# A change to a kernel

A Trainium2 kernel in raw Bass. Each change is traced through the code before it is run; then its result is given, and at the end why.

## The inputs

The reference program's inputs, by name, type and shape:

~~~text
x: float32 [4, 256, 256]
ctx_512: float32 [4, 256, 64]
L0_xattn_W0: float32 [8, 64, 32]
L0_xattn_a_self0: float32 [8, 32]
L0_xattn_a_neigh0: float32 [8, 32]
L0_xattn_b0: float32 [8, 32]
L0_xattn_W1: float32 [8, 256, 32]
L0_xattn_a_self1: float32 [8, 32]
L0_xattn_a_neigh1: float32 [8, 32]
L0_xattn_b1: float32 [8, 32]
L0_ffn_gate_w: float32 [16, 256]
L0_ffn_w_gate: float32 [16, 256, 176]
L0_ffn_w_up: float32 [16, 256, 176]
L0_ffn_w_down: float32 [16, 176, 256]
L0_ffn_sw_gate: float32 [256, 352]
L0_ffn_sw_up: float32 [256, 352]
L0_ffn_sw_down: float32 [352, 256]
L1_xattn_Wq: float32 [2048, 256]
L1_xattn_w_kc_q: float32 [16, 128, 192]
L1_xattn_w_kc_kv: float32 [16, 128, 64]
L1_xattn_W_qr: float32 [16, 192, 64]
L1_xattn_W_kr: float32 [16, 64, 64]
L1_xattn_Wo: float32 [256, 2048]
L1_ffn_w13: float32 [1408, 256]
L1_ffn_w2: float32 [256, 704]
L1_ffn_norm_w: float32 [704]
~~~

## The kernel

This version passes the check below. Parts that the changes do not touch are left out, as marked.

~~~python
from contextlib import ExitStack
import numpy as np
import concourse.bass as bass
from concourse import mybir
F32 = mybir.dt.float32
F16 = mybir.dt.float16
BF16 = mybir.dt.bfloat16
U32 = mybir.dt.uint32
ALU = mybir.AluOpType
ACT = mybir.ActivationFunctionType
AX_X = mybir.AxisListType.X
P = 128
B, S, D = 4, 256, 256
T = B * S
NT = T // P
TB = S // P
KT = D // P
CD = 64
GH, GO = 8, 32
E, TOPK, IE, CAP = 16, 4, 176, 128
IS = 352
AH, AK, AQ, AR = 16, 128, 192, 64
# ... lines 23 to 29 left out
PAIRS = HEADS // 2
# ... lines 31 to 38 stand in the diff
        early.setdefault(2 * q + 6, []).append(("back", q))
    for k in range(1, 2 * B):
        if k > 1:
            late.setdefault(4 * k - 5, []).append(("rows", k))
# ... lines 43 to 48 left out
    for u in range(PAIRS + TAIL):
        names += early.get(u, []) + late.get(u, [])
    return early, late, {w: n + 1 for n, w in enumerate(names)}
EARLY, LATE, MIX = mix_order()
# ... lines 53 to 64 stand in the diff
FB = ((0, 1, 5), (2, 3, 4))
FIRST = {14: 0, 16: 1, 22: 2, 24: 3, 28: 4, 30: 5}
def build(nc, a, out):
    ctx = ExitStack()
    with ctx:
        def sb(name, shape, dt=F32):
            return ctx.enter_context(nc.sbuf_tensor(name, shape, dt))
        def sem(name):
            return ctx.enter_context(nc.semaphore(name))
        bank = [ctx.enter_context(nc.psum_tensor(f"bank{i}", [P, 512], F32)) for i in range(8)]
        X = sb("X", [P, NT, D])
        ident = sb("ident", [P, P])
# ... lines 77 to 85 left out
        Pw = sb("Pw", [P, AH // 2, D])
        work = sb("work", [P, 19200])
        place = [0]
        def at(shape, rows=P, dt=F32):
            n = int(np.prod(shape)) * (1 if dt is F32 else 0.5)
            lo = place[0]
            place[0] += int(n)
            assert place[0] <= 19200, place[0]
            x = work[0:rows, lo:place[0]]
            x = x if dt is F32 else x.bitcast(dt)
            names = "abcd"[:len(shape)]
            return x.rearrange(f"p ({' '.join(names)}) -> p {' '.join(names)}", **dict(zip(names[1:], shape[1:])))
# ... lines 98 to 138 left out
        identf = sb("identf", [P, P], F16)
        ccol = sb("ccol", [P, 1])
        ccolh = sb("ccolh", [P, 1])
# ... lines 142 to 151 left out
        wq = arena[:, 0:4096].rearrange("p (h d) -> p h d", h=AH)
        wo = arena[:, 4096:8192].rearrange("p (h d) -> p h d", h=AH)
        kcqT = arena[0:96, 8192:12288].rearrange("p (t n) -> p t n", t=2)
        qrT = arena[0:AR, 12288:15360].rearrange("p (h q) -> p h q", h=AH)
        krT = arena[0:AR, 15360:16384].rearrange("p (h c) -> p h c", h=AH)
        kckv = arena[:, 16384:17408].rearrange("p (h c) -> p h c", h=AH)
        xg = at([E, XW])
        junk = at([2, 512], dt=F16)
        cumT = at([T], E, F16)
        early3 = Nw[:, :, :].rearrange("p a c -> p (a c)")
        sgs = early3[:, 0:512]
        smid = early3[:, 512:2048].rearrange("p (i c) -> p i c", i=3)
        IH = IE // 2
        xgT = sb("xgT", [P, 2, KT * CAP])
        esg = sb("esg", [P, 2, IE])
        emid = sb("emid", [P, 2, IE])
        emidT = sb("emidT", [IH, 2, 2 * CAP])
        eoS = sb("eoS", [P, 4, D])
        zeros = eoS[:, 0, :]
        upperf = eoS[:, 1, 0:P]
# ... lines 172 to 184 stand in the diff
        swd = sw[:, 2 * KT * IS:2 * KT * IS + 3 * D].rearrange("p (k n) -> p k n", k=3)
# ... lines 186 to 197 left out
        kvr = sb("kvr", [P, NT, 2, CD])
# ... lines 199 to 205 left out
        kT2 = work[:, spare + 4096:spare + 5120].rearrange("p (b s) -> p b s", b=B)
# ... lines 207 to 258 left out
        ld_wq = sem("ld_wq")
        ld_wo = sem("ld_wo")
# ... lines 261 to 306 left out
        n_evac = sem("n_evac")
        p_mm = sem("p_mm")
        p_evac = sem("p_evac")
# ... lines 310 to 314 left out
        cum_mm = sem("cum_mm")
        cumT_ready = sem("cumT_ready")
        ct_mm = sem("ct_mm")
        cnt_dve = sem("cnt_dve")
        cnt_act = sem("cnt_act")
        idx_ready = sem("idx_ready")
# ... lines 321 to 323 left out
        xgT_ready = sem("xgT_ready")
        emidT_mm = sem("emidT_mm")
        emidT_ready = sem("emidT_ready")
        shg_mm = sem("shg_mm")
        shs_ready = sem("shs_ready")
        shm_ready = sem("shm_ready")
        shd_mm = sem("shd_mm")
        shd_add = sem("shd_add")
# ... lines 332 to 334 left out
        exd_mm = sem("exd_mm")
        exo_ready = sem("exo_ready")
        kvr_ready = sem("kvr_ready")
        kvT_mm = sem("kvT_mm")
        kvT_ready = sem("kvT_ready")
# ... lines 340 to 343 left out
        l2_T_evac = sem("l2_T_evac")
# ... lines 345 to 378 left out
        pool_step = sem("pool_step")
# ... lines 380 to 386 stand in the diff
        def _(sp):
# ... lines 388 to 390 left out
            def load_rows(g):
                sp.dma_start(X[:, g * TB:(g + 1) * TB, :], rows_of[:, g * TB:(g + 1) * TB, :]).then_inc(ld_rows[g], 16)
            sp.dma_start(ident[:, :], a["ident"]).then_inc(ld_ident, 16)
# ... lines 394 to 406 left out
            sp.dma_start(swd[0:IS - 2 * P, 2, :], a["swd"][2 * P:IS, :]).then_inc(ld_ffn0, 16)
# ... lines 408 to 411 left out
            sp.dma_start(krT, a["krT"].rearrange("r (h c) -> r h c", h=AH)).then_inc(ld_attn, 16)
# ... lines 413 to 426 stand in the diff
                for t in range(NT + 1):
                    sp.dma_start(y[t * P:(t + 1) * P, :], zeros).then_inc(st_z, 16)
            def load_split(c):
                if c < 4:
                    k, u = divmod(c, 2)
                    dst, src = wst[:, c % 2, :], a["w13T"][k * P:(k + 1) * P, u * HID:(u + 1) * HID]
                else:
                    m = min(P, HID - (c - 4) * P)
                    dst, src = wst[0:m, c % 2, 0:D], a["w2T"][(c - 4) * P:(c - 4) * P + m, :]
                if c >= 2:
                    sp.wait_ge(wst_free, c - 1)
                sp.dma_start(dst, src).then_inc(ld_w13[c % 2], 16)
# ... lines 439 to 445 stand in the diff
                             ).then_inc(st_x, 16)
# ... lines 447 to 468 stand in the diff
                for i in range(2):
                    sp.dma_start(ysb[i][:, b * TB:(b + 1) * TB, :],
                                 ysum[i][b * S:(b + 1) * S, :].rearrange("(t p) d -> p t d", p=P)).then_inc(ld_rows[b], 16)
            sp.wait_ge(n_evac, 4)
            sp.wait_ge(p_evac, 4)
# ... lines 474 to 481 left out
        def _(pe):
# ... lines 483 to 626 left out
            def shared_in(n, what):
                wt, bk = (swg, GB[n]) if what == "gate" else (swu, UB[n])
# ... lines 629 to 637 stand in the diff
                    pe.wait_ge(e_done, HEADS)
                pe.wait_ge(mix_evac, MIX["normed", 2 * c + 1])
                for k in range(KT):
                    mm = pe.matmul(bank[bk][0:m, :], wt[:, k, i * P:i * P + m], xlnT[:, k, c * 512:(c + 1) * 512],
# ... lines 642 to 658 left out
            for u in range(-2, PAIRS + TAIL):
# ... lines 660 to 672 left out
                if u in AHEAD:
                    what, n = AHEAD[u]
# ... lines 675 to 687 stand in the diff
# ... lines 688 to 695 left out
            def cum_transposes():
                pe.wait_ge(cum_ready, 1)
                cb = bank[5][:, :].bitcast(F16)
                for t in range(NT):
                    mm = pe.transpose(cb[0:E, t * P:(t + 1) * P], cumh[:, t, :], identf[:, :])
# ... lines 701 to 712 stand in the diff
                    shared_in(n, what)
                elif what == "down":
                    shared_down(n)
                elif what == "rank":
                    rank_sums()
                elif what == "cum":
                    cum_transposes()
                else:
# ... lines 721 to 736 stand in the diff
                    mm = pe.matmul(bank[e % 2][:, 0:2 * IE], xgT[:, e % 2, k * CAP:(k + 1) * CAP], wgu[slot(e)][:, k, :],
                                   start=k == 0, stop=k == 1)
# ... lines 739 to 761 stand in the diff
# ... lines 762 to 765 left out
                if 2 <= s <= E + 1:
# ... lines 767 to 772 stand in the diff
            shared_in(5, "gate")
            shared_in(5, "up")
# ... lines 775 to 783 left out
            pe.wait_ge(shd_add, NT)
            for q in range(4):
                pe.wait_ge(cT_evac, q + 1)
                for j in (2 * q, 2 * q + 1):
                    for t in range(2):
                        c = (j % 2 * 2 + t) * P
# ... lines 790 to 795 stand in the diff
                for j in range(4 * q, 4 * q + 4):
                    for h in (2 * j, 2 * j + 1):
                        for t in range(2):
                            mm = pe.matmul(bank[2 + q][h % 2 * CD:(h % 2 + 1) * CD, j % 4 * P:(j % 4 + 1) * P],
# ... lines 800 to 807 left out
            pe.wait_ge(ld_wq, 16)
            for q in range(4):
                pe.wait_ge(c_evac, 4)
                pe.wait_ge(d_evac, q // 2 + 1)
                for h in range(4 * q, 4 * q + 4):
                    mm = pe.matmul(bank[q][h % 2 * CD:(h % 2 + 1) * CD, h % 4 // 2 * D:(h % 4 // 2 + 1) * D],
# ... lines 814 to 828 stand in the diff
                    for t in range(2):
# ... lines 830 to 839 stand in the diff
                    pe.wait_ge(f_q1T, 2)
                for k in range(KT):
                    for t in range(TB):
                        c = k * S + t * P
                        mm = pe.transpose(bank[7][:, c:c + P], xln[:, t, k * P:(k + 1) * P], ident[:, :])
# ... lines 845 to 850 stand in the diff
                                   start=k == 0, stop=k == 1)
# ... lines 852 to 857 stand in the diff
# ... lines 858 to 865 left out
            def att_scores(g):
                b, j = divmod(g, AH // 2)
                pe.wait_ge(q_evac, QUERY[b, j] + 1)
                for t in range(TB):
                    for h in range(2):
# ... lines 871 to 876 stand in the diff
                                       skip_group_check=True)
                        if t == 1:
# ... lines 879 to 884 stand in the diff
                for m in range(TB):
                    for h in range(2):
                        mm = pe.matmul(bank[4][h * CD:(h + 1) * CD, 0:S], kvr[:, b * TB + m, 0, :],
                                       ET2[:, g % 2, h, m, :], start=m == 0, stop=m == 1,
                                       tile_position=(0, h * CD))
# ... lines 890 to 895 stand in the diff
                for t in range(TB):
                    for j in range(AH // 2):
# ... lines 898 to 914 stand in the diff
            def ff_in_transposes(n):
                pe.wait_ge(f_q1, n + 1)
                pe.wait_ge(f_q1T, n)
                if n < 6:
                    pe.wait_ge(l2_T_evac, min(n // 2 + 3, B))
# ... lines 920 to 926 left out
            def ff_in(n):
                bk = FB[n % 2]
# ... lines 929 to 951 left out
            def ff_back_transposes(n):
                pe.wait_ge(f_t2, n + 1)
                pe.wait_ge(q_evac, STEPS + 1)
                pe.wait_ge(f_q1T, {2: 7}.get(n, 6 if n < 2 else NT))
# ... lines 956 to 970 left out
            for g in range(STEPS):
# ... lines 972 to 974 left out
                if g + 2 < STEPS:
                    att_queries(*divmod(g + 2, AH // 2))
                if g % 8 == 5 and g // 8 + 1 < B:
# ... lines 978 to 983 stand in the diff
# ... lines 984 to 1001 left out
        def _(act):
# ... lines 1003 to 1011 left out
            def mix_taken(what, dst, src):
                act.wait_ge(mix_mm, MIX[what])
                act.activation(dst, src, ACT.Copy).then_inc(mix_evac, 1)
            def hi_part(k):
# ... lines 1016 to 1018 left out
                act.activation(hi[:, :], bank[5][:, 0:S], ACT.Copy).then_inc(hi_ready, 1)
                act.activation(left[:, :], bank[5][:, 0:S], ACT.Copy).then_inc(mix_evac, 1)
            def fold(i):
                act.wait_ge(x_mm, i + 1)
                act.activation(bank[XB[i % 4]][:, :], bank[XB[i % 4]][:, :], ACT.Relu, scale=-0.8).then_inc(folded, 1)
# ... lines 1024 to 1043 left out
            def elu_below(k):
                act.wait_ge(y_exp, k + 1)
                act.activation(Ee[:, k % 2, :, :], Ee[:, k % 2, :, :], ACT.Relu, bias=ones32[:, 0:1],
                               scale=-1.0).then_inc(elu_step, 1)
            act.wait_ge(wa_mm, 1)
            act.activation(wrow[0][:, 0, :], bank[0][0:CD, 0:P], ACT.Copy).then_inc(wa_ready, 1)
# ... lines 1050 to 1064 left out
            def shared_silu(n):
                m = min(P, IS - n % 3 * P)
                act.wait_ge(shg_mm, 2 * n + 1)
                if n > 0:
                    act.wait_ge(shm_ready, n)
                act.activation(sgs[0:m, :], bank[GB[n]][0:m, :], ACT.Silu).then_inc(shs_ready, 1)
            for u in range(-2, PAIRS + TAIL):
# ... lines 1072 to 1087 left out
                if u - 2 in AHEAD and AHEAD[u - 2][0] == "up":
                    shared_silu(AHEAD[u - 2][1])
            act.wait_ge(route_exp_in, B)
# ... lines 1091 to 1097 stand in the diff
                    shared_silu(n)
                elif what == "count":
                    later_tokens(n)
            def rows_taken(e):
# ... lines 1102 to 1108 stand in the diff
                    act.wait_ge(exm_ready, e - 1)
                act.activation(esg[:, e % 2, :], bank[e % 2][:, 0:IE], ACT.Silu).then_inc(exs_ready, 1)
            def expert_out(e):
                act.wait_ge(exd_mm, e + 1)
                if e == 0:
# ... lines 1114 to 1120 stand in the diff
                if 1 <= s <= E:
# ... lines 1122 to 1128 stand in the diff
                               ACT.Copy).then_inc(cT_evac, 1)
            for q in range(4):
# ... lines 1131 to 1136 stand in the diff
                               ACT.Copy).then_inc(dT_evac, 1)
            for q in range(2):
                act.wait_ge(d_mm, q + 1)
                act.activation(dK[:, 4 * q:4 * q + 4, :].rearrange("p j c -> p (j c)"), bank[4 + q][:, :],
                               ACT.Copy).then_inc(d_evac, 1)
            for q in range(4):
                act.wait_ge(nT_mm, q + 1)
# ... lines 1144 to 1158 stand in the diff
                    act.wait_ge(q_mm, QUERY[b - 2, AH // 2 - 1] + 1)
                act.activation(xT3[:, b % 2, :, :].rearrange("p k s -> p (k s)"), bank[7][:, :],
                               ACT.Copy).then_inc(l2_T_evac, 1)
            def att_query_evac(b, j):
# ... lines 1163 to 1165 left out
                act.activation(qT[:, j, :], bank[6][:, 0:S], ACT.Copy).then_inc(q_evac, 1)
            def att_back_evac(g):
                act.wait_ge(et2_mm, 2 * g + 1 + 1)
                act.wait_ge(cx_mm, max(g, 1))
                act.activation(ET2[:, g % 2, 0, :, :].rearrange("p t s -> p (t s)"), bank[2][:, :],
                               ACT.Copy).then_inc(et2_act, 1)
            def att_exp(g, h):
# ... lines 1173 to 1176 left out
                for t in range(TB):
                    act.activation(E2[:, g % 2, t, h, :], bank[SB[(2 * g + h) % 3]][:, t * S:(t + 1) * S], ACT.Exp,
                                   bias=nmx[:, g % 2, t, h:h + 1],
# ... lines 1180 to 1184 left out
            def ff_relu(n):
                bk = FB[n % 2]
# ... lines 1187 to 1190 left out
                for lo, w, m in ((0, 512, 0), (512, HID - 512, 2)):
                    act.activation(r1[:, lo:lo + w], bank[bk[m]][:, 0:w], ACT.Relu,
                                   scale=is1[:, n:n + 1]).then_inc(f_relu, 1)
# ... lines 1194 to 1199 left out
            def ff_back_evac(n):
                act.wait_ge(f_q2T_mm, n + 1 + 1)
                if n >= 2:
                    act.wait_ge(f_o_mm, n - 2 + 1 + 1)
# ... lines 1204 to 1213 stand in the diff
            for g in range(STEPS):
                if g >= 2:
                    att_back_evac(g - 2)
                att_exp(g, 0)
# ... lines 1218 to 1223 stand in the diff
                    ff_in_evac(FIRST[g - 1])
# ... lines 1225 to 1242 left out
        def _(dve):
# ... lines 1244 to 1249 left out
            steps = [0]
            def link(ins, base=0, alone=False):
                steps[0] += 1
                ins.then_inc(dve_step, 1)
                count = base + steps[0]
                if alone:
                    count = dve.to_reg(count)
                    dve.wait_ge(consts_ready, 1)
                dve.wait_ge(dve_step, count)
# ... lines 1259 to 1386 left out
            def shared_mid(n):
                m = min(P, IS - n % 3 * P)
                dve.wait_ge(shs_ready, n + 1)
                dve.wait_ge(shg_mm, 2 * n + 2)
                if n >= 3:
                    dve.wait_ge(shd_mm, 4)
                dve.tensor_tensor(smid[0:m, n % 3, :], sgs[0:m, :], bank[UB[n]][0:m, :],
                                  ALU.mult).then_inc(shm_ready, 1)
# ... lines 1395 to 1437 left out
            def cumulative():
                dve.wait_ge(rank_mm, 1)
                dve.tensor_tensor(cumh[:, :, :], bank[4][:, 0:NT * E].rearrange("p (t e) -> p t e", t=NT), sel[:, :, :],
                                  ALU.add).then_inc(cum_ready, 1)
            def weights():
                dve.wait_ge(route_exp, 1)
                link(dve.tensor_reduce(ssum[:, :], prob[:, :, :], AX_X, ALU.add), base)
                link(dve.reciprocal(srec[:, :], ssum[:, :]), base)
# ... lines 1446 to 1451 stand in the diff
                dve.tensor_tensor(wgt[:, :, :], wgt[:, :, :], srec[:, :].unsqueeze(2).to_broadcast([P, NT, E]),
# ... lines 1453 to 1463 stand in the diff
                dve.wait_ge(cnt_act, 4 * q + 4)
                dve.wait_ge(cnt_dve, 4 * q + 4)
                link(dve.scalar_tensor_tensor(tokf[:, es], cnt1[:, es], 0.5, cnt0[:, es], ALU.mult, ALU.add), base)
                dve.tensor_scalar(idxg[:, es], tokf[:, es], 256.0, float(T - 1), ALU.add, ALU.min).then_inc(idx_ready, 1)
# ... lines 1468 to 1488 stand in the diff
                    x = wst[:, c % 2, :]
                    y = w13p[:, step // 2, k, u * HID:(u + 1) * HID]
                else:
                    m = min(P, HID - (c - 4) * P)
                    x = wst[0:m, c % 2, 0:D]
                    y = w2p[0:m, step // 2, c - 4, :]
                if step == 0:
                    dve.wait_ge(ld_w13[c % 2], 16 * (c // 2 + 1))
                ins = dve.tensor_copy(y, x) if step % 2 == 0 else dve.tensor_tensor(x, x, y, ALU.subtract)
                if step == 4:
                    ins.then_inc(wst_free, 1)
                else:
                    link(ins, base)
            def expert_mid(e):
# ... lines 1503 to 1505 left out
                dve.scalar_tensor_tensor(emid[:, e % 2, :], esg[:, e % 2, :], xg[:, e, D + e:D + e + 1],
                                         bank[e % 2][:, IE:2 * IE], ALU.mult, ALU.mult).then_inc(exm_ready, 1)
            def expert_turned(e):
                dve.wait_ge(emidT_mm, e + 1)
                if e >= 2:
# ... lines 1511 to 1528 stand in the diff
                dve.wait_ge(ld_rows[b], 16 * 3)
                dve.wait_ge(shd_add, NT)
# ... lines 1531 to 1536 left out
                                      ALU.mult).then_inc(l2_xln, 1)
# ... lines 1538 to 1543 stand in the diff
                dve.tensor_copy(ET2[:, g % 2, 1, :, :].rearrange("p t s -> p (t s)"),
# ... lines 1545 to 1561 left out
            def att_add(b):
                dve.wait_ge(o_mm, b + 1 + 1)
                xb = X[:, bass.ds(b * TB, TB), :].rearrange("p t d -> p (t d)")
                dve.tensor_tensor(xb, xb, bank[7][:, :], ALU.add).then_inc(x3_ready, 1)
# ... lines 1566 to 1572 left out
            def ff_first_integers(n, base):
# ... lines 1574 to 1577 left out
                dve.tensor_scalar(tmp1[:, n % 2, :], xln[:, n % 2, :], scl1[:, 0:1], ROUND, ALU.mult,
                                  ALU.add).then_inc(f_q1, 1)
            def ff_gate(n, base):
                bk = FB[n % 2]
# ... lines 1582 to 1649 left out
        def _(pool):
# ... lines 1651 to 1657 left out
            def outer_rows(k):
# ... lines 1659 to 1662 left out
                for odd in range(2):
                    pool.tensor_scalar(selfs[:, k % 2, odd, :], parts[:, :], pickrow[:, 2 + 2 * odd:3 + 2 * odd],
                                       pickrow[:, 3 + 2 * odd:4 + 2 * odd], ALU.mult, ALU.add).then_inc(outer_ready, 1)
                pool.tensor_scalar(neighs[:, k % 2, :], parts[:, :], pickrow[:, 7:8], pickrow[:, 6:7], ALU.mult,
                                   ALU.add).then_inc(outer_ready, 1)
            def shift(i):
                for t in range(TB):
                    pool.wait_ge(masked, 2 * i + t + 1)
                    pool.tensor_scalar(L[:, i % 4, t, :], L[:, i % 4, t, :], -1.0, M[:, i % 4, t:t + 1],
                                       ALU.mult, ALU.add).then_inc(d_ready, 1)
# ... lines 1673 to 1703 left out
            pool.tensor_copy(kvr[:, :, 1, :], kvr[:, :, 0, :]).then_inc(kvr_ready, 1)
            def gather(e):
                pool.wait_ge(idx_ready, e // 4 * 2 + 1)
                pool.indirect_dma_start(out=xg[:, e, :], out_offset=None, in_=xrows[:, :],
# ... lines 1708 to 1713 stand in the diff
                pool.indirect_dma_start(out=ysum[e % 2][:, :],
                                        out_offset=bass.IndirectOffsetOnAxis(ap=idxs[:, e:e + 1], axis=0),
# ... lines 1716 to 1729 stand in the diff
# ... lines 1730 to 1807 left out
~~~

## The check

Each version is built for the chip and then run in the instruction-level simulator with its race detector on. The run must end, and the outputs must be finite and agree with the reference within bounds. A version can fail by a data race, a semaphore race, a deadlock, NaN or inf, wrong values, a read of memory that it has not written, or a refusal by the build. The simulator fills memory that was never written with NaN and refuses most reads of bytes that still belong to an earlier tile.

## Change 1, to the kernel above

~~~diff
--- before.py
+++ after.py
@@ -31,8 +31,8 @@
 TAIL = 12
 ZROW = E * CAP
 XB = (0, 1, 6, 7)
-GB, UB = (0, 1, 0, 1, 0, 6), (2, 3, 2, 3, 2, 7)
-NW, NA = 11, 6
+GB, UB = (0, 1, 0, 0, 2, 6), (2, 3, 2, 1, 3, 7)
+NW, NL, GL = 11, 5, 12
 def mix_order():
     early, late = {}, {0: [("rows", 1)], 1: [("weights", 0)]}
     for q in range(4 * B):
@@ -53,12 +53,16 @@
 AHEAD = {PAIRS + 3 + i: w for i, w in enumerate([(what, n) for n in range(3) for what in ("gate", "up")])}
 def shared_order():
     steps = [("down", 0), ("down", 1), ("rank", 0), ("down", 2), ("cum", 0), ("down", 3)]
+    steps += [("count", e) for e in range(4)]
     for e, step in enumerate([("gate", 3), ("up", 3), ("gate", 4), ("up", 4)]):
-        steps += [("count", e), step]
-    return steps + [("count", e) for e in range(4, E)]
+        steps += [step, ("count", 4 + e)]
+    return steps
 SHARED = shared_order()
+BESIDE = {0: (8,), 1: (9, 10), 2: (11, 12), 3: (13, 14), 4: (15,)}
 def slot(e):
-    return e if e < NW else e - (NW - NA)
+    return e if e < NW else e - NW
+def later_bank(e):
+    return 4 if e % 2 == 1 and e < 8 else 7
 STEPS = B * AH // 2
 QUERY = {divmod(n, AH // 2): n + 1 for n in range(STEPS)}
 SB = (0, 1, 5)
@@ -172,13 +176,13 @@
         place[0] = 6144
         EW = KT * 2 * IE + 2 * D
         wgu, wd = [], []
-        for i in range(NA):
+        for i in range(NL):
+            wgu.append(at([KT, 2 * IE]))
+            wd.append(at([2, D], IH))
+        for i in range(NW - NL):
             x = arena[:, i * EW:(i + 1) * EW]
             wgu.append(x[:, 0:KT * 2 * IE].rearrange("p (k n) -> p k n", k=KT))
             wd.append(x[0:IH, KT * 2 * IE:EW].rearrange("p (j d) -> p j d", j=2))
-        for i in range(NW - NA):
-            wgu.append(at([KT, 2 * IE]))
-            wd.append(at([2, D], IH))
         sw = sb("sw", [P, 2 * KT * IS + 3 * D])
         swg = sw[:, 0:KT * IS].rearrange("p (k n) -> p k n", k=KT)
         swu = sw[:, KT * IS:2 * KT * IS].rearrange("p (k n) -> p k n", k=KT)
@@ -380,7 +384,7 @@
         zero_ready = sem("zero_ready")
         big_ready = sem("big_ready")
         ld_early = sem("ld_early")
-        ld_we = [sem(f"ld_we{i}") for i in range(NW - NA)]
+        ld_we = [sem(f"ld_we{i}") for i in range(NL)]
         g_ld = [sem(f"g_ld{i}") for i in range(E // 2)]
         block = ctx.enter_context(nc.Block())
         @block.sync
@@ -413,14 +417,14 @@
             sp.dma_start(kckv, a["kckv"].rearrange("k (h c) -> k h c", h=AH)).then_inc(ld_attn, 16)
             def load_expert(e):
                 f = slot(e)
-                done = ld_early if e < NA else ld_we[f - NA]
+                done = ld_we[f] if f < NL else ld_early
                 if e >= NW:
-                    sp.wait_ge(exd_mm, e - (NW - NA) + 1)
+                    sp.wait_ge(exd_mm, e - NW + 1)
                 gw, uw = (a[n][e, :, :].rearrange("(k p) n -> p k n", p=P) for n in ("wg", "wu"))
                 sp.dma_start(wgu[f][:, :, 0:IE], gw).then_inc(done, 16)
                 sp.dma_start(wgu[f][:, :, IE:2 * IE], uw).then_inc(done, 16)
                 sp.dma_start(wd[f], a["wd"][e, :, :].rearrange("(j p) n -> p j n", p=IH)).then_inc(done, 16)
-            for e in range(NA):
+            for e in range(NL, NW):
                 load_expert(e)
             sp.wait_ge(zero_ready, 1)
             for y in ysum:
@@ -439,7 +443,7 @@
             for g in range(B):
                 if g == B - 1:
                     sp.wait_ge(mix_mm, MIX["back", 4 * B - 1])
-                    for e in range(NA, NW):
+                    for e in range(NL):
                         load_expert(e)
                 sp.wait_ge(xln_ready, 2 * g + 2)
                 sp.dma_start(xrows[g * S:(g + 1) * S, 0:D].rearrange("(t p) d -> p t d", p=P), xln[:, :, :],
@@ -447,22 +451,18 @@
             sp.wait_ge(wgt_ready, 1)
             sp.dma_start(xrows[:, D:XW].rearrange("(t p) e -> p t e", p=P), wgt[:, :, :]).then_inc(st_x, 16)
             sp.wait_ge(kvr_ready, 1)
-            for c in range(5):
+            load_split(0)
+            load_split(1)
+            for e in range(NW, E):
+                load_expert(e)
+            load_split(2)
+            sp.wait_ge(exd_mm, 9)
+            sp.dma_start(wq, a["wq"].rearrange("(h k) d -> k h d", k=P)).then_inc(ld_wq, 16)
+            load_split(3)
+            sp.wait_ge(exd_mm, NW)
+            sp.dma_start(wo, a["woT"].rearrange("(h k) d -> k h d", k=P)).then_inc(ld_wo, 16)
+            for c in range(4, 10):
                 load_split(c)
-            load_expert(11)
-            load_split(5)
-            load_expert(12)
-            load_expert(13)
-            load_split(6)
-            load_expert(14)
-            load_expert(15)
-            load_split(7)
-            sp.wait_ge(exd_mm, 4)
-            sp.dma_start(wq, a["wq"].rearrange("(h k) d -> k h d", k=P)).then_inc(ld_wq, 16)
-            sp.wait_ge(exd_mm, NA)
-            sp.dma_start(wo, a["woT"].rearrange("(h k) d -> k h d", k=P)).then_inc(ld_wo, 16)
-            load_split(8)
-            load_split(9)
             for i in range(2):
                 sp.wait_ge(st_y[i], 16 * (E // 2))
             for b in range(B):
@@ -629,9 +629,12 @@
                 c, i = divmod(n, 3)
                 m = min(P, IS - i * P)
                 if n == 5:
-                    pe.wait_ge(emidT_ready, E)
-                elif n >= 2:
-                    pe.wait_ge(shm_ready, n - 1)
+                    pe.wait_ge(cnt_dve, E)
+                    pe.wait_ge(cnt_act, E)
+                elif n >= 3:
+                    pe.wait_ge(shd_add, bk + 1)
+                elif n == 2:
+                    pe.wait_ge(shm_ready, 1)
                 else:
                     pe.wait_ge(ld_sh, 16 * 2)
                     pe.wait_ge(masked, 2 * HEADS)
@@ -675,13 +678,13 @@
                     shared_in(n, what)
             def shared_down(t):
                 pe.wait_ge(shm_ready, 3 * (t // 4) + 3)
-                if t % 4 >= 2:
+                if t >= 6:
                     pe.wait_ge(shd_add, t - 1)
                 elif t >= 4:
                     pe.wait_ge(exo_ready, E)
                 for i in range(3):
                     m = min(P, IS - i * P)
-                    mm = pe.matmul(bank[(6 if t < 4 else 4) + t % 2][:, 0:D], smid[0:m, i, t % 4 * P:(t % 4 + 1) * P], swd[0:m, i, :],
+                    mm = pe.matmul(bank[t if t < 4 else 4 + t % 2][:, 0:D], smid[0:m, i, t % 4 * P:(t % 4 + 1) * P], swd[0:m, i, :],
                                    start=i == 0, stop=i == 2)
                 mm.then_inc(shd_mm, 1)
             def rank_sums():
@@ -701,12 +704,12 @@
                 mm.then_inc(cum_mm, 1)
             def counts_spread(e):
                 pe.wait_ge(cumT_ready, 1)
-                for h, done in ((0, cnt_dve), (1, cnt_act)):
-                    if e > 0:
+                for h, done, bk in ((0, cnt_dve, 5 + e % 2), (1, cnt_act, later_bank(e))):
+                    if h == 1 and e > 8:
                         pe.wait_ge(done, e)
-                    else:
-                        pe.wait_ge(shd_add, 4)
-                    pe.matmul(bank[6 + h][:, :], identf[0:E, e:e + 1].to_broadcast([E, P]), cumT[:, h * 512:(h + 1) * 512],
+                    elif e >= 2:
+                        pe.wait_ge(done, e - 1)
+                    pe.matmul(bank[bk][:, :], identf[0:E, e:e + 1].to_broadcast([E, P]), cumT[:, h * 512:(h + 1) * 512],
                               start=True, stop=True).then_inc(ct_mm, 1)
             for what, n in SHARED:
                 if what in ("gate", "up"):
@@ -721,16 +724,16 @@
                     counts_spread(n)
             def expert_rows(e):
                 pe.wait_ge(g_ld[e // 2], 32)
-                if e < 2:
+                if e == 0:
                     pe.wait_ge(shm_ready, 5)
                 else:
-                    pe.wait_ge(xgT_ready, e - 1)
+                    pe.wait_ge(xgT_ready, e)
                 for k in range(KT):
-                    mm = pe.transpose(bank[2 + e % 2][:, k * CAP:(k + 1) * CAP], xg[:, e, k * P:(k + 1) * P], ident[:, :])
+                    mm = pe.transpose(bank[2][:, k * CAP:(k + 1) * CAP], xg[:, e, k * P:(k + 1) * P], ident[:, :])
                 mm.then_inc(xgT_mm, 1)
             def expert_in(e):
                 pe.wait_ge(xgT_ready, e + 1)
-                pe.wait_ge(ld_early, 48 * NA) if e < NA else pe.wait_ge(ld_we[slot(e) - NA], 48 * (e // NW + 1))
+                pe.wait_ge(ld_we[slot(e)], 48 * (e // NW + 1)) if slot(e) < NL else pe.wait_ge(ld_early, 48 * (NW - NL))
                 if e >= 2:
                     pe.wait_ge(exm_ready, e - 1)
                 for k in range(KT):
@@ -739,23 +742,20 @@
                 mm.then_inc(exg_mm, 1)
             def expert_turn(e):
                 pe.wait_ge(exm_ready, e + 1)
-                if e < 2:
-                    pe.wait_ge(cnt_dve, E)
-                    pe.wait_ge(cnt_act, E)
-                else:
-                    pe.wait_ge(emidT_ready, e - 1)
+                if e > 0:
+                    pe.wait_ge(emidT_ready, e)
                 for j in range(2):
-                    mm = pe.transpose(bank[6 + e % 2][0:IH, j * CAP:(j + 1) * CAP], emid[:, e % 2, j * IH:(j + 1) * IH],
+                    mm = pe.transpose(bank[3][0:IH, j * CAP:(j + 1) * CAP], emid[:, e % 2, j * IH:(j + 1) * IH],
                                       ident[:, :])
                 mm.then_inc(emidT_mm, 1)
             def expert_down(e):
                 pe.wait_ge(emidT_ready, e + 1)
-                if e < 2:
-                    pe.wait_ge(cumT_ready, 1)
+                if e == 0:
+                    pe.wait_ge(cnt_act, 8)
                 else:
-                    pe.wait_ge(exo_ready, e - 1)
+                    pe.wait_ge(exo_ready, e)
                 for j in range(2):
-                    mm = pe.matmul(bank[4 + e % 2][:, 0:D], emidT[:, e % 2, j * CAP:(j + 1) * CAP], wd[slot(e)][:, j, :],
+                    mm = pe.matmul(bank[4][:, 0:D], emidT[:, e % 2, j * CAP:(j + 1) * CAP], wd[slot(e)][:, j, :],
                                    start=j == 0, stop=j == 1)
                 mm.then_inc(exd_mm, 1)
             for s in range(E + 3):
@@ -767,6 +767,8 @@
                     expert_turn(s - 2)
                 if s >= 3:
                     expert_down(s - 3)
+                for e in BESIDE.get(s, ()):
+                    counts_spread(e)
             pe.wait_ge(exm_ready, E)
             pe.wait_ge(xgT_ready, E)
             pe.wait_ge(emidT_ready, E)
@@ -790,6 +792,14 @@
                         mm = pe.transpose(bank[(4, 5, 0, 1)[q]][0:96, c:c + P], cT[:, j, t * 96:(t + 1) * 96],
                                           ident[:, :])
                 mm.then_inc(c_mm, 1)
+            pe.wait_ge(kvr_ready, 1)
+            for n in range(B):
+                for t in range(TB):
+                    c = (n % 2 * TB + t) * P
+                    mm = pe.transpose(bank[6 + n // 2][:, c:c + P],
+                                      kvr[:, n * TB + t, :, :].rearrange("p a c -> p (a c)"), ident[:, :])
+                if n % 2 == 1:
+                    mm.then_inc(kvT_mm, 1)
             for q in range(2):
                 pe.wait_ge(cT_evac, 4)
                 pe.wait_ge(c_evac, 2 * q + 2)
@@ -814,15 +824,21 @@
                                    dK[:, h // 2, h % 2 * CD:(h % 2 + 1) * CD], wq[:, h, :], start=True, stop=True,
                                    tile_position=(0, h % 2 * CD))
                 mm.then_inc(nT_mm, 1)
-            pe.wait_ge(ld_wo, 16)
-            for q in range(4):
+            def output_weights(q):
                 pe.wait_ge(d_evac, 2)
-                pe.wait_ge(p_evac, max(q - 1, 0))
+                pe.wait_ge(ld_wo, 16)
+                bk = (4, 5, 4, 7)[q]
+                if q == 2:
+                    pe.wait_ge(p_evac, 1)
+                elif q == 3:
+                    pe.wait_ge(l2_T_evac, 1)
                 for h in range(4 * q, 4 * q + 4):
-                    mm = pe.matmul(bank[4 + q % 2][h % 2 * CD:(h % 2 + 1) * CD, h % 4 // 2 * D:(h % 4 // 2 + 1) * D],
+                    mm = pe.matmul(bank[bk][h % 2 * CD:(h % 2 + 1) * CD, h % 4 // 2 * D:(h % 4 // 2 + 1) * D],
                                    kckv[:, h, :], wo[:, h, :], start=True, stop=True,
                                    tile_position=(0, h % 2 * CD))
                 mm.then_inc(p_mm, 1)
+            output_weights(0)
+            output_weights(1)
             for q in range(4):
                 pe.wait_ge(nT_evac, q + 1)
                 for j in (2 * q, 2 * q + 1):
@@ -830,10 +846,10 @@
                         c = (j % 2 * 2 + t) * P
                         mm = pe.transpose(bank[q][:, c:c + P], nT[:, j, t * P:(t + 1) * P], ident[:, :])
                 mm.then_inc(n_mm, 1)
-            pe.wait_ge(n_evac, 4)
-            pe.wait_ge(p_evac, 4)
             def att_ln_transposes(b):
                 pe.wait_ge(l2_xln, b * 2 + 2)
+                if b == 1:
+                    pe.wait_ge(p_evac, 4)
                 if b >= 2:
                     pe.wait_ge(x3_ready, b)
                 if b == 3:
@@ -845,6 +861,7 @@
                 mm.then_inc(l2_T_mm, 1)
             def att_queries(b, j):
                 pe.wait_ge(l2_T_evac, b + 1)
+                pe.wait_ge(n_evac, j // 2 + 1)
                 pe.wait_ge(q_evac, QUERY[b, j])
                 for k in range(KT):
                     mm = pe.matmul(bank[6][:, 0:S], Nw[:, k, j * P:(j + 1) * P], xT3[:, b % 2, k, :],
@@ -852,6 +869,8 @@
                 mm.then_inc(q_mm, 1)
             def att_back_transposes(g):
                 pe.wait_ge(en2_ready, 4 * g + 4 + 1)
+                if g == 0:
+                    pe.wait_ge(n_evac, 4)
                 for h in range(2):
                     if h == 0:
                         pe.wait_ge(et2_act, g + 1)
@@ -871,6 +890,10 @@
                         n = 2 * g + h
                         if n >= 3 and t == 0:
                             pe.wait_ge(ex2_ready, 2 * (n - 3) + 2 + 1)
+                        elif n == 2 and t == 0:
+                            pe.wait_ge(p_evac, 2)
+                        elif t == 0:
+                            pe.wait_ge(n_evac, 2)
                         rows = slice(h * CD, (h + 1) * CD)
                         mm = pe.matmul(bank[SB[n % 3]][:, t * S:(t + 1) * S], qT[rows, j, t * P:(t + 1) * P],
                                        kT2[rows, b, :], start=t == 0, stop=True, tile_position=(h * CD, 0),
@@ -879,6 +902,8 @@
                             mm.then_inc(sc_mm, 1)
             def att_context(g):
                 b = g // (AH // 2)
+                if g == 0:
+                    pe.wait_ge(p_evac, 3)
                 pe.wait_ge(cx_evac, g + 1)
                 pe.wait_ge(et2_act, g + 1 + 1)
                 pe.wait_ge(et2_dve, g + 1 + 1)
@@ -890,6 +915,7 @@
                 mm.then_inc(cx_mm, 1)
             def att_output(b):
                 pe.wait_ge(cx_evac, b * 8 + 8 + 1)
+                pe.wait_ge(p_evac, 4)
                 pe.wait_ge(x3_ready, b + 1)
                 pe.wait_ge(l2_T_evac, min(b + 2, B))
                 pe.wait_ge(f_q1T, 2 * b)
@@ -898,17 +924,7 @@
                         mm = pe.matmul(bank[7][:, t * D:(t + 1) * D], cxT[:, j, t * P:(t + 1) * P], Pw[:, j, :],
                                        start=j == 0, stop=j == AH // 2 - 1)
                 mm.then_inc(o_mm, 1)
-            def kv_transposes(b):
-                if b > 0:
-                    pe.wait_ge(kvT_ready, b)
-                for t in range(TB):
-                    mm = pe.transpose(bank[6][:, t * P:(t + 1) * P],
-                                      kvr[:, b * TB + t, :, :].rearrange("p a c -> p (a c)"), ident[:, :])
-                mm.then_inc(kvT_mm, 1)
-            pe.wait_ge(kvr_ready, 1)
-            for n in range(B):
-                kv_transposes(n)
-            pe.wait_ge(kvT_ready, B)
+            pe.wait_ge(kvT_ready, 2)
             att_ln_transposes(0)
             att_queries(0, 0)
             att_queries(0, 1)
@@ -978,6 +994,8 @@
                     att_ln_transposes(g // 8 + 1)
                 if g % 8 == 2 and g >= 8:
                     att_output(g // 8 - 1)
+                if g < 2:
+                    output_weights(g + 2)
                 if g - 1 in FIRST:
                     ff_in_transposes(FIRST[g - 1])
                 if g >= 2:
@@ -1091,7 +1109,7 @@
             act.activation(prob[:, :, :], prob[:, :, :], ACT.Exp).then_inc(route_exp, 1)
             def later_tokens(e):
                 act.wait_ge(ct_mm, 2 * e + 2)
-                act.activation(junk[:, 1, :], bank[7][:, :], ACT.Sign, bias=ccolh[:, :], scale=-1.0,
+                act.activation(junk[:, 1, :], bank[later_bank(e)][:, :], ACT.Sign, bias=ccolh[:, :], scale=-1.0,
                                accum_out=cnt1[:, e:e + 1]).then_inc(cnt_act, 1)
             for what, n in SHARED:
                 if what == "gate":
@@ -1102,7 +1120,7 @@
                 act.wait_ge(xgT_mm, e + 1)
                 if e >= 2:
                     act.wait_ge(exg_mm, e - 1)
-                act.activation(xgT[:, e % 2, :], bank[2 + e % 2][:, 0:KT * CAP], ACT.Copy).then_inc(xgT_ready, 1)
+                act.activation(xgT[:, e % 2, :], bank[2][:, 0:KT * CAP], ACT.Copy).then_inc(xgT_ready, 1)
             def expert_silu(e):
                 act.wait_ge(exg_mm, e + 1)
                 if e >= 2:
@@ -1114,7 +1132,7 @@
                     act.wait_ge(st_z, 16 * 2 * (NT + 1))
                 if e >= 4:
                     act.wait_ge(st_y[e % 2], 16 * (e // 2 - 1))
-                act.activation(eoS[:, e % 4, :], bank[4 + e % 2][:, 0:D], ACT.Copy).then_inc(exo_ready, 1)
+                act.activation(eoS[:, e % 4, :], bank[4][:, 0:D], ACT.Copy).then_inc(exo_ready, 1)
             for s in range(E + 3):
                 if s < E:
                     rows_taken(s)
@@ -1122,7 +1140,10 @@
                     expert_silu(s - 1)
                 if s >= 3:
                     expert_out(s - 3)
+                for e in BESIDE.get(s, ()):
+                    later_tokens(e)
             shared_silu(5)
+            act.wait_ge(exd_mm, E)
             for q in range(4):
                 act.wait_ge(cT_mm, q + 1)
                 act.activation(cT[:, 2 * q:2 * q + 2, :].rearrange("p j q -> p (j q)"), bank[q][:, 0:2 * AQ],
@@ -1131,6 +1152,10 @@
                 act.wait_ge(c_mm, q + 1)
                 act.activation(cQ[:, 2 * q:2 * q + 2, :, :].rearrange("p j t c -> p (j t c)"),
                                bank[(4, 5, 0, 1)[q]][0:96, :], ACT.Copy).then_inc(c_evac, 1)
+            for i in range(2):
+                act.wait_ge(kvT_mm, i + 1)
+                act.activation(kT2[:, 2 * i:2 * i + 2, :].rearrange("p b s -> p (b s)"), bank[6 + i][:, :],
+                               ACT.Copy).then_inc(kvT_ready, 1)
             for q in range(2):
                 act.wait_ge(dT_mm, q + 1)
                 act.activation(dT[:, 4 * q:4 * q + 4, :].rearrange("p j k -> p (j k)"), bank[2 + q][:, :],
@@ -1144,15 +1169,19 @@
                 act.activation(nT[:, 2 * q:2 * q + 2, :].rearrange("p j d -> p (j d)"), bank[q][:, :],
                                ACT.Copy).then_inc(nT_evac, 1)
             act.wait_ge(wst_free, 10)
-            for q in range(4):
+            def output_weights_taken(q):
                 act.wait_ge(p_mm, q + 1)
-                act.activation(Pw[:, 2 * q:2 * q + 2, :].rearrange("p j d -> p (j d)"), bank[4 + q % 2][:, :],
+                act.activation(Pw[:, 2 * q:2 * q + 2, :].rearrange("p j d -> p (j d)"), bank[(4, 5, 4, 7)[q]][:, :],
                                ACT.Copy).then_inc(p_evac, 1)
-            for q in range(4):
+            def query_weights_taken(q):
                 act.wait_ge(n_mm, q + 1)
                 src = bank[q][:, :].rearrange("p (j t c) -> p t j c", j=2, t=2)
                 dst = Nw[:, :, q * 4 * CD:(q + 1) * 4 * CD].rearrange("p t (j c) -> p t j c", j=2)
                 act.activation(dst, src, ACT.Copy).then_inc(n_evac, 1)
+            output_weights_taken(0)
+            output_weights_taken(1)
+            for q in range(4):
+                query_weights_taken(q)
             def att_ln_evac(b):
                 act.wait_ge(l2_T_mm, b + 1)
                 if b >= 2:
@@ -1204,10 +1233,6 @@
                 act.activation(q2T[:, n % 2, 0:4 * P], bank[6][:, :], ACT.Identity, bias=unround[:, :]).then_inc(act_step, 1)
                 act.activation(q2T[:, n % 2, 4 * P:6 * P], bank[FB[n % 2][2]][:, 0:2 * P], ACT.Identity,
                                bias=unround[:, :]).then_inc(f_q2T, 1)
-            act.wait_ge(exd_mm, E)
-            for n in range(B):
-                act.wait_ge(kvT_mm, n + 1)
-                act.activation(kT2[:, n, :], bank[6][:, 0:S], ACT.Copy).then_inc(kvT_ready, 1)
             att_ln_evac(0)
             att_query_evac(0, 0)
             att_query_evac(0, 1)
@@ -1218,6 +1243,8 @@
                 att_exp(g, 1)
                 if g + 2 < STEPS:
                     att_query_evac(*divmod(g + 2, AH // 2))
+                if g < 2:
+                    output_weights_taken(g + 2)
                 if g % 8 == 5 and g // 8 + 1 < B:
                     att_ln_evac(g // 8 + 1)
                 if g - 1 in FIRST:
@@ -1446,6 +1473,7 @@
                 link(dve.tensor_tensor(prob[:, :, :], prob[:, :, :], srec[:, :].unsqueeze(2).to_broadcast([P, NT, E]),
                                        ALU.mult), base)
                 link(dve.tensor_tensor(wgt[:, :, :], prob[:, :, :], sel[:, :, :], ALU.mult), base)
+            def weights_scaled():
                 link(dve.tensor_reduce(ssum[:, :], wgt[:, :, :], AX_X, ALU.add), base)
                 link(dve.tensor_scalar(ssum[:, :], ssum[:, :], 1e-20, None, ALU.add), base)
                 link(dve.reciprocal(srec[:, :], ssum[:, :]), base)
@@ -1453,11 +1481,11 @@
                                   ALU.mult).then_inc(wgt_ready, 1)
             def shared_add(t):
                 dve.wait_ge(shd_mm, t + 1)
-                dve.tensor_tensor(X[:, t, :], X[:, t, :], bank[(6 if t < 4 else 4) + t % 2][:, 0:D],
+                dve.tensor_tensor(X[:, t, :], X[:, t, :], bank[t if t < 4 else 4 + t % 2][:, 0:D],
                                   ALU.add).then_inc(shd_add, 1)
             def first_tokens(e):
                 dve.wait_ge(ct_mm, 2 * e + 1)
-                dve.tensor_scalar(junk[:, 0, :], bank[6][:, :], ccol[:, :], 0.0, ALU.is_le, ALU.add,
+                dve.tensor_scalar(junk[:, 0, :], bank[5 + e % 2][:, :], ccol[:, :], 0.0, ALU.is_le, ALU.add,
                                   accum_out=cnt0[:, e:e + 1]).then_inc(cnt_dve, 1)
             def slots_tokens(q):
                 es = slice(4 * q, 4 * q + 4)
@@ -1468,21 +1496,26 @@
                 link(dve.tensor_scalar(tokm[:, es], tokf[:, es], float(T - 256), None, ALU.is_ge), base)
                 link(dve.scalar_tensor_tensor(tokd[:, es], tokm[:, es], ccol[:, 0:1], tokf[:, es], ALU.mult, ALU.add), base)
                 dve.tensor_scalar(idxs[:, es], tokd[:, es], 256.0, None, ALU.add).then_inc(idx_ready, 1)
-            for what, n in SHARED:
-                if what == "up":
-                    shared_mid(n)
-                elif what == "down":
-                    shared_add(n)
-                elif what == "rank":
-                    cumulative()
-                elif what == "cum":
-                    weights()
-                    dve.wait_ge(cum_mm, 1)
-                    dve.tensor_copy(cumT[:, :], bank[5][:, :].bitcast(F16)[0:E, :]).then_inc(cumT_ready, 1)
-                elif what == "count":
-                    first_tokens(n)
-                    if n % 4 == 3:
-                        slots_tokens(n // 4)
+            def counted(e):
+                first_tokens(e)
+                if e % 4 == 3:
+                    slots_tokens(e // 4)
+            weights()
+            cumulative()
+            weights_scaled()
+            dve.wait_ge(cum_mm, 1)
+            dve.tensor_copy(cumT[:, :], bank[5][:, :].bitcast(F16)[0:E, :]).then_inc(cumT_ready, 1)
+            shared_add(0)
+            for e in range(4):
+                counted(e)
+            for t in range(1, 4):
+                shared_add(t)
+            counted(4)
+            shared_mid(3)
+            counted(5)
+            counted(6)
+            shared_mid(4)
+            counted(7)
             def split_weights(c, step):
                 if c < 4:
                     k, u = divmod(c, 2)
@@ -1511,18 +1544,20 @@
                     dve.wait_ge(exd_mm, e - 1)
                 dve.tensor_copy(emidT[:, e % 2, :], bank[6 + e % 2][0:IH, 0:2 * CAP]).then_inc(emidT_ready, 1)
             done = 0
-            for s in range(1, E + 2):
-                if s <= E:
+            for s in range(E + 2):
+                if 1 <= s <= E:
                     expert_mid(s - 1)
                 if s >= 2:
                     expert_turned(s - 2)
-                while done < min(40, (s - 2) * 5 // 2):
+                for e in BESIDE.get(s, ()):
+                    counted(e)
+                while done < min(30, (s - 4) * 5 // 2):
                     split_weights(*divmod(done, 5))
                     done += 1
             shared_mid(5)
             for t in range(4, NT):
                 shared_add(t)
-            for n in range(done, 50):
+            for n in range(done, 40):
                 split_weights(*divmod(n, 5))
             def combine(b):
                 xb = X[:, b * TB:(b + 1) * TB, :]
@@ -1538,6 +1573,8 @@
             combine(0)
             layernorm_stats(0, base, l2_veps)
             att_ln_apply(0)
+            for n in range(40, 50):
+                split_weights(*divmod(n, 5))
             def att_back_evac(g):
                 dve.wait_ge(et2_mm, 2 * g + 2 + 1)
                 dve.wait_ge(cx_mm, max(g, 1))
@@ -1708,6 +1745,7 @@
                                         in_offset=bass.IndirectOffsetOnAxis(ap=idxg[:, e:e + 1], axis=0),
                                         ).then_inc(g_ld[e // 2], 16)
             def scatter(e):
+                pool.wait_ge(idx_ready, e // 4 * 2 + 2)
                 pool.wait_ge(exo_ready, e + 1)
                 if e >= 2:
                     pool.wait_ge(st_y[e % 2], 16 * (e // 2))
@@ -1716,14 +1754,13 @@
                                         in_=eoS[:, e % 4, :], in_offset=None, compute_op=ALU.add,
                                         ).then_inc(st_y[e % 2], 16)
             pool.wait_ge(st_x, 16 * (B + 1))
-            for e in range(NW):
+            for e in range(GL):
                 gather(e)
             pool.wait_ge(st_z, 16 * 2 * (NT + 1))
-            pool.wait_ge(idx_ready, 8)
             for e in range(E):
                 scatter(e)
-                if e + NW < E:
-                    gather(e + NW)
+                if e + GL < E:
+                    gather(e + GL)
             root(1, l2_veps, l2_rstd)
             def normalise(g):
                 pool.wait_ge(ri2_ready, g + 1 + 1)
~~~

### Trace

1. The hunks in order, without judgement.
- Constants: `GB, UB` become (0,1,0,0,2,6), (2,3,2,1,3,7); NW=11, NL=5, GL=12.
- `shared_order` puts counts 0-3 first, then 4-7 between gates and ups. `BESIDE` holds counts 8-15; `slot` and `later_bank` are changed or new.
- Weight slots: five in `work`, six in `arena`; `ld_we` has NL entries.
- SP: `load_expert` semaphores, early experts 5-10, late 0-4, and the order of split, `wq` and `wo` loads.
- PE `shared_in`, `shared_down`: new waits; downs 0-3 go to banks 0-3.
- PE `counts_spread`: banks 5/6 for the first half, 4/7 for the second.
- PE `expert_rows` to bank 2, `expert_turn` to bank 3, `expert_down` to bank 4; the `BESIDE` counts follow each s.
- PE: kv transposes into banks 6 and 7; `output_weights` into banks 4,5,4,7, two of them moved into the attention loop; new `n_evac` and `p_evac` waits.
- ACT: matching bank changes for `later_tokens`, `rows_taken`, `expert_out`, kT2 and Pw.
- DVE: `weights` split in two; `shared_add` and `first_tokens` banks; explicit order of the shared part; the expert loop starts at s=0; 10 split steps moved later.
- Pool: GL gathers first; the scatter's `idx_ready` wait is per group.

2. Weight slots. slot(0..10)=0..10 and slot(11..15)=0..4. Expert 11 loads into slot 0 after `sp.wait_ge(exd_mm, e - NW + 1)`, that is 1, so expert 0's down product is finished. PE waits `48 * (e // NW + 1)` = 96 on `ld_we[0]`. Expert 15 waits exd_mm 5, slot 4. Experts 5-10 raise ld_early to 288 = 48*6. Consistent.

3. Is the shared order live? PE issues down 0, 1, rank, down 2, cum, down 3, counts 0-3, gate 3, count 4, up 3, count 5, gate 4, count 6, up 4, count 7. DVE runs weights, cumulative, weights_scaled, cumT, add 0, counted 0-3, add 1-3, counted 4, mid 3, counted 5, 6, mid 4, counted 7. Count 2 on PE needs cnt_dve 1 and cnt_act 1, met by counts 0. Gate 3 (bank 0) needs shd_add 1, up 3 (bank 1) needs 2, gate 4 (bank 2) needs 3, up 4 (bank 3) needs 4. DVE gives add 1-3 after counted 3, which needs cnt_act 4 only; ACT's counts 0-3 precede its silu 3. DVE counted 4 needs ct_mm 9, issued after gate 3 (shd_add 1) and before up 3. No cycle appears.

4. Count banks. e=0: banks 5, 7; e=1: 6, 4; e=2: 5 after cnt_dve 1, 7 after cnt_act 1; e=3: 6 after 2, 4 after 2. Bank 4 held the rank sums, which `cumulative` reads before `cumT_ready`, and e=0 waits for cumT_ready. For e=8, the second half goes to bank 7, last read by count 6, under cnt_act>=7. For e=9 the wait is cnt_act>=9, since bank 7 is now the only one. All of these readers are covered.

5. Expert banks on PE. `expert_rows(0)` takes bank 2 after shm_ready 5, so shared_mid(4) and silu(4) are done. expert_in(0) and expert_in(1) use banks 0 and 1, freed by the same wait. `expert_turn(0)` writes bank 3:
`mm = pe.transpose(bank[3][0:IH, j * CAP:(j + 1) * CAP], ...)`, after exm_ready 1; bank 3's old reader shared_mid(4) precedes it on DVE. `expert_down(0)` writes bank 4 after cnt_act 8, so count 7's reader is done. The PE side holds.

6. Who takes each of those banks? Rows: ACT `bank[2][:, 0:KT * CAP]`, matched. Down: ACT `bank[4][:, 0:D]`, matched. Turn: DVE, whose line stands in the last DVE hunk but one as unchanged context:
`dve.tensor_copy(emidT[:, e % 2, :], bank[6 + e % 2][0:IH, 0:2 * CAP]).then_inc(emidT_ready, 1)`.
The transposes go to bank 3 and the copy still reads bank 6 or 7. No printed line moves bank 3 into emidT. So emidT receives count sums rather than the turned product.

7. What else touches bank 6 around that copy? DVE at s=1: expert_mid(0), counted(9), counted(10), giving cnt_dve 11. At s=2: expert_mid(1), then expert_turned(0) after emidT_mm 1 reads bank 6, rows 0-87, columns 0-255, then counted(11).
PE at s=2: expert_rows(2), expert_in(1), expert_turn(0) (emidT_mm 1), and then `counts_spread(11)`. Its first half goes to bank 5 + 11 % 2 = 6, behind only `pe.wait_ge(done, e - 1)`, cnt_dve>=10. That was reached by first_tokens(9), before expert_turned(0).
emidT_ready 1 is first waited on by expert_turn(1) at s=3, later in PE's queue. Nothing orders the full-bank write of bank 6 after the DVE read, and nothing orders the read after the write.

8. Could the emidT_mm wait hide it? It sets only the earliest time of the read, and the matmul follows the transpose directly on PE, so both are released together. The Trainium skill's PSUM page says that a TensorE write and a VectorE access in one bank and quadrant at once raise a collision, and that the guard must be by bank and quadrant. Partitions 0-87 overlap the write's 0-127, so disjointness gives no escape.

9. Bank 7 repeats it. expert_turned(1) at DVE s=3 reads bank 7. PE at s=3 issues expert_turn(1), expert_down(0), counts_spread(13), whose second half writes bank 7 after cnt_act>=13. That is an ACT count, and expert_down(0) needs only emidT_ready 1, so the DVE read for e=1 is unordered with that write too.

10. Remaining places, briefly. The kv transposes use banks 6 and 7, two batches each of 2*128 columns, and ACT copies 512 columns; kvT_ready 2 guards the next use. Pw q=2 goes to bank 4 after p_evac 1, q=3 to bank 7 after l2_T_evac 1; `att_ln_transposes(1)` waits p_evac 4, and att_context(0) waits p_evac 3 before reusing bank 4. Scatter e waits idx_ready e//4*2+2, the end of its own group. Gathers 8-11 need idx_ready 5, made by counted(11) at DVE s=2. The g_ld[0..1] needed before that come from gathers 0-3, so no cycle arises there.

11. Weighing. The stale bank index gives wrong expert outputs on every schedule, but that shows only at the final comparison. The values in banks 6 and 7 are finite count sums, so no NaN is expected at that read, and no semaphore is missing, so no hang. The unordered accesses to bank 6 at s=2 exist on every schedule and are met long before the outputs. The forecast is that the race detector reports PE's counts_spread(11) against DVE's expert_turned(0), with wrong values behind it.

Verdict before the run: it fails with a data race (chance of passing: 3 in 100).

### Result

The version failed with a data race.

~~~text
RaceCondition: Single-core race (core 0)
WRITE(work) without proper synchronization with prior op WRITE(work) which is DVE instruction #464, but this WRITE is only synchronized with DVE instructions through #462.
Prior Instruction I-5835 : DVE TensorScalarPtr wait:S[ct_mm]>=1 out=[dt.float16@work_set+8704:[[38400, 128], [1, 512]], dt.float32@cnt0_set:[[16, 128], [1, 1]]] in=[dt.float32@bank5_set:[[512, 128], [1, 512]], dt.float32@ccol_set:[[1, 128], [1, 1]], 0] op0=AluOpType.is_le reverse0=False op1=AluOpType.add reverse1=False apply_transpose=False is_tensor_scalar_addr=False is_scalar_tensor_tensor=False is_tensor_tensor_scan=False negate_second_output=False  update:S[cnt_dve]++1
Current Instruction I-5837 : DVE TensorScalarPtr wait:S[ct_mm]>=3 out=[dt.float16@work_set+8704:[[38400, 128], [1, 512]], dt.float32@cnt0_set+1:[[16, 128], [1, 1]]] in=[dt.float32@bank6_set:[[512, 128], [1, 512]], dt.float32@ccol_set:[[1, 128], [1, 1]], 0] op0=AluOpType.is_le reverse0=False op1=AluOpType.add reverse1=False apply_transpose=False is_tensor_scalar_addr=False is_scalar_tensor_tensor=False is_tensor_tensor_scan=False negate_second_output=False  update:S[cnt_dve]++1
~~~

## Trying a fix

The message pairs `first_tokens(0)` (I-5835, DVE #464, `ct_mm` 1) with `first_tokens(1)` (I-5837, `ct_mm` 3). Both write `junk[:, 0, :]`, at `work_set+8704`; I-5837 is synchronized only through #462. Before the change, `counts_spread(e)` waited for `done` to reach e, so `ct_mm` 2e+1 implied `cnt_dve` e. The new `pe.wait_ge(done, e - 1)`, and no wait at e=1, suit the alternating banks but leave the shared scratch row unordered. `later_tokens` loses the same order on `junk[:, 1, :]` through `cnt_act` for e up to 8. Each reader must wait for its own previous count; waiting there keeps PE's lead. Separately, steps 6 to 9 are right that `expert_turned` must read bank 3, where `expert_turn` writes.

~~~diff
--- before.py
+++ after.py
@@ -1110,4 +1110,6 @@
             def later_tokens(e):
                 act.wait_ge(ct_mm, 2 * e + 2)
+                if e > 0:
+                    act.wait_ge(cnt_act, e)
                 act.activation(junk[:, 1, :], bank[later_bank(e)][:, :], ACT.Sign, bias=ccolh[:, :], scale=-1.0,
                                accum_out=cnt1[:, e:e + 1]).then_inc(cnt_act, 1)
@@ -1486,4 +1488,6 @@
             def first_tokens(e):
                 dve.wait_ge(ct_mm, 2 * e + 1)
+                if e > 0:
+                    dve.wait_ge(cnt_dve, e)
                 dve.tensor_scalar(junk[:, 0, :], bank[5 + e % 2][:, :], ccol[:, :], 0.0, ALU.is_le, ALU.add,
                                   accum_out=cnt0[:, e:e + 1]).then_inc(cnt_dve, 1)
@@ -1543,5 +1547,5 @@
                 if e >= 2:
                     dve.wait_ge(exd_mm, e - 1)
-                dve.tensor_copy(emidT[:, e % 2, :], bank[6 + e % 2][0:IH, 0:2 * CAP]).then_inc(emidT_ready, 1)
+                dve.tensor_copy(emidT[:, e % 2, :], bank[3][0:IH, 0:2 * CAP]).then_inc(emidT_ready, 1)
             done = 0
             for s in range(E + 2):
~~~

Each scratch write now follows completion of the previous one on its engine. The awaited counts come from earlier instructions in the same queue, so they add no cycle. Bank 3 is rewritten only after `emidT_ready` e, which matches the corrected copy and leaves banks 6 and 7 to the counts. The remaining risk is a hidden overlap in left-out allocations, chiefly the later use of `wst` and the earlier write of `kT2`; the printed bank and load orders otherwise trace cleanly. Chance of passing: 72 in 100.

The patched version passed the check.

The run bears out the patch as a whole; the bank 3 hunk was not tested alone, and nothing ran on a chip. The waits cure the reported race and the same gap on ACT, giving up the overlap of consecutive counts' scratch writes on each engine, while PE keeps its lead. "Each reader must wait for its own previous count" is too strong: the kernel before the change had this order through PE's wait.

## Why change 1 failed

The rule that a same-engine overwrite on DVE needs an ordering path, a semaphore wait or an explicit drain, comes from the message. Before the change, PE's wait for the previous count supplied that path by way of `ct_mm`. For `emidT` the rule is plainer: the copy must read the bank that its semaphore announces.

No printed line reads junk, and the sums go to separate columns of `cnt0`. Mixed junk bytes would likely harm nothing on a chip, so for this pair only the checker objects.

The trace in hindsight. The forecast of a data race was right, but by a wrong cause: the reported pair is in `junk`, at counts 0 and 1, before the expert loop.

Step 4 was the place to find it. It traced the relaxed waits for bank readers only and never asked where `first_tokens` and `later_tokens` write.

Step 11 is false in "the race detector reports PE's counts_spread(11) against DVE's expert_turned(0)"; both reported instructions are on DVE.

Steps 6 and 7 hold and name a second fault in the code, which the patched version lacks. Its race and wrong values were not run to a report. The results leave them open.

To carry over. When a change relaxes a producer's wait, check each consumer's outputs too, scratch ones included: the old wait may have been the only order between two writes of one buffer on the same engine.
